# A change to a kernel

A Trainium2 kernel in raw Bass. Each change is traced through the code before it is run; then its result is given, and at the end why.

## The inputs

From the reference program:

~~~python
kernel_name = 'mk_dlrm_tower_d1_rec_r8_782db6'
~~~

The reference program's inputs, by name, type and shape:

~~~text
dense_ctx: float32 [2048, 16]
ids: int32 [2048, 32]
tbl_0: float32 [125000, 64]
tbl_1: float32 [1000, 64]
tbl_2: float32 [1000, 64]
tbl_3: float32 [1250, 64]
tbl_4: float32 [12500, 64]
tbl_5: float32 [1000, 64]
tbl_6: float32 [1250, 64]
tbl_7: float32 [12500, 64]
tbl_8: float32 [1250, 64]
tbl_9: float32 [1000, 64]
tbl_10: float32 [12500, 64]
tbl_11: float32 [1250, 64]
tbl_12: float32 [125000, 64]
tbl_13: float32 [125000, 64]
tbl_14: float32 [12500, 64]
tbl_15: float32 [12500, 64]
tbl_16: float32 [1000, 64]
tbl_17: float32 [12500, 64]
tbl_18: float32 [1000, 64]
tbl_19: float32 [1250, 64]
tbl_20: float32 [1000, 64]
tbl_21: float32 [12500, 64]
tbl_22: float32 [12500, 64]
tbl_23: float32 [1250, 64]
tbl_24: float32 [1000, 64]
tbl_25: float32 [1250, 64]
tbl_26: float32 [1000, 64]
tbl_27: float32 [1000, 64]
tbl_28: float32 [1000, 64]
tbl_29: float32 [1250, 64]
tbl_30: float32 [1000, 64]
tbl_31: float32 [1250, 64]
W_top1: float32 [544, 512]
b_top1: float32 [512]
W_top2: float32 [512, 256]
b_top2: float32 [256]
W_top3: float32 [256, 1]
L0_rec_kernels: float32 [496, 64, 64]
~~~

## The kernel

This version passes the check below. Lines that stand in the diff are not repeated here, as marked.

~~~python
from contextlib import ExitStack
import concourse.bass as bass
# ... lines 3 to 92 stand in the diff
            return ctx.enter_context(nc.sbuf_tensor(name, shape, dt))
        def pb(name, shape, dt=fp32):
# ... lines 95 to 173 stand in the diff
            nc.gpsimd.memset(ident[:], 0.0).then_inc(zeroed, 1)
# ... lines 175 to 469 stand in the diff
    from concourse.bass_utils import run_bass_kernel_spmd
# ... lines 471 to 495 stand in the diff
        "w3": np.ascontiguousarray(np.asarray(inputs["W_top3"]).reshape(H2 // P, P).T),
    }
    for f in range(F):
        arrays[f"tbl_{f}"] = np.ascontiguousarray(inputs[f"tbl_{f}"])
    nc = bacc.Bacc("TRN2", target_bir_lowering=False, num_devices=1)
    aps = {name: nc.dram_tensor(f"in_{name}", a.shape, mybir.dt.from_np(a.dtype), kind="ExternalInput").ap()
           for name, a in arrays.items()}
    out = nc.dram_tensor("out_y", (1, B), mybir.dt.float32, kind="ExternalOutput").ap()
    dlrm_tower(nc, aps["ids"], [aps[f"tbl_{f}"] for f in range(F)], aps["kmat"], aps["dense_t"],
               aps["w1"], aps["b1"], aps["w2"], aps["b2"], aps["w3"], out)
    r = run_bass_kernel_spmd(nc, [{f"in_{n}": a for n, a in arrays.items()}], core_ids=[0])
    return np.asarray(r.results[0]["out_y"]).reshape(B, 1)
~~~

## The check

Each version is built for the chip and then run in the instruction-level simulator with its race detector on. The run must end, and the outputs must be finite and agree with the reference within bounds. A version can fail by a data race, a semaphore race, a deadlock, NaN or inf, wrong values, a read of memory that it has not written, or a refusal by the build. The simulator fills memory that was never written with NaN and refuses most reads of bytes that still belong to an earlier tile.

## Change 1, to the kernel above

~~~diff
--- before.py
+++ after.py
@@ -3,90 +3,65 @@
 from concourse import mybir
 B, F, D = 2048, 32, 64
 DENSE, H1, H2 = 16, 512, 256
-HALVES = 2
-HB = B // HALVES
-NB = 512
-CH = HB // NB
-TILES = HB // 128
+P = 128
+NQ = 4
+QB = B // NQ
+TILES = QB // P
 STAGES = F // 2
+GATHERS = 2 * TILES
+GR = 4
+PR = 7
 MR = 3
-PR = 5
-P = 128
 def pair_index(i, j):
     return i * F - i * (i + 1) // 2 + j - i - 1
-def make_slots():
-    slots = []
-    for s in range(F):
-        i = F - 1 - s
-        if s % 2 == 0:
-            slots.append((s, None))
-        slots += [(s, m) for m in range(F // 2 - 1, (i + 1) // 2 - 1, -1)]
-    return slots
-SLOTS = make_slots()
-NS = len(SLOTS)
-UNITS = [(s, m) for s, m in SLOTS if m is not None]
-NU = len(UNITS)
-UNIT_OF = {}
-SLOT_OF = []
-for _k, (_s, _m) in enumerate(SLOTS):
-    if _m is not None:
-        UNIT_OF[_k] = len(SLOT_OF)
-        SLOT_OF.append(_k)
-FIRST = [[t for t, _ in SLOTS].index(s) for s in range(F)]
-UNITS_UPTO = [sum(1 for s, _ in UNITS if s <= t) for t in range(F)]
-BLOCK = 32
-BLOCKS = (NS + BLOCK - 1) // BLOCK
-ZROWS = 2 * NS
-ZIN = ZROWS + DENSE
-KC = (ZIN + P - 1) // P
-KLAST = ZIN - (KC - 1) * P
-KB = 4
-KBATCH = NU // KB
-KLEAD = 2
-KLOAD = 3
-REDUCES = NS // 2
-def block_size(b):
-    return min(BLOCK, NS - b * BLOCK)
-def first(S):
-    return S // F * NS + FIRST[S % F]
-AHEAD = 2
-TRANSPOSE_AT = {}
-STAGE_SLOT = {}
-for _G in range(AHEAD, HALVES * STAGES):
-    _k = min(first(2 * _G - 1), 12 * _G - 21) if _G < STAGES else NS - 94 + 18 * (_G - STAGES)
-    STAGE_SLOT[_G] = _k
-    for _c in range(CH):
-        TRANSPOSE_AT.setdefault(_k + _c, []).append((_G, _c))
-SPLIT_AT, STACK_AT = {}, {}
-for _G in range(AHEAD, HALVES * STAGES):
-    _k = min(max(STAGE_SLOT[_G] + 3, first(2 * _G - 3)), first(2 * _G) - 1)
-    SPLIT_AT.setdefault(_k, []).append(_G)
-    STACK_AT.setdefault(min(_k + 2, first(2 * _G)), []).append(2 * _G)
-    STACK_AT.setdefault(max(min(_k + 2, first(2 * _G)), first(2 * _G - 2)), []).append(2 * _G + 1)
-GATHERS = 2 * TILES
-GATHER_AT = {}
-for _G in range(AHEAD, HALVES * STAGES):
-    for _n in range(GATHERS):
-        _k = STAGE_SLOT[_G - 2] + CH if _G - 2 >= AHEAD else 0
-        GATHER_AT.setdefault(_k + (_n if _G >= STAGES else 0), []).append((_G, _n))
-POOL_K = 42
-def k_batches(h, k, lead):
-    if k not in UNIT_OF or UNIT_OF[k] % KB:
-        return ()
-    g = h * KBATCH + UNIT_OF[k] // KB + lead
-    return (g,) if g < HALVES * KBATCH else ()
-def units_upto(S):
-    return S // F * NU + UNITS_UPTO[S % F]
-def reduces_of_unit(g):
-    return (g // NU * NS + SLOT_OF[g % NU]) // 2 + 1
-def z_row(k, t):
-    b, kk = divmod(k, BLOCK)
-    return b * 2 * BLOCK + (kk % 2) * block_size(b) + 2 * (kk // 2) + t
+DOUBLES = []
+FIRST = []
+for _a in range(STAGES):
+    FIRST.append(len(DOUBLES))
+    DOUBLES += [(_a, _a, _m, _m) for _m in range(_a)]
+    if _a % 2:
+        DOUBLES.append((_a - 1, _a, _a - 1, _a))
+ND = len(DOUBLES)
+GROUP = 4
+NG = ND // GROUP
+QUADS = ND // 2
+BATCH = [[("u", 2 * g), ("u", 2 * g + 1)] for g in range(NG)]
+for _s, _g in enumerate((19, 22, 27, 29)):
+    BATCH[_g].append(("s", _s))
+BLOCK_ENDS = [1, 9, 17, 24, 31]
+BLOCK_OF = [sum(g > e for e in BLOCK_ENDS) for g in range(NG)]
+NB = len(BLOCK_ENDS)
+ROW = {}
+for _b in range(NB):
+    _all = [x for g in range(NG) if BLOCK_OF[g] == _b for x in BATCH[g]]
+    assert len(_all) <= 16
+    for _n, _x in enumerate(_all):
+        ROW[_x] = (_b, _n, len(_all))
+DENSE_ROW = 16
+SUMS_UPTO = [sum(1 for h in range(g + 1) for k, _ in BATCH[h] if k == "s") for g in range(NG)]
+K_LOADS = [4, 4, 8] + [16] * 7
+K_OF = [n for n, size in enumerate(K_LOADS) for _ in range(size)]
+BEFORE, AFTER = {}, {}
+for _a in range(STAGES):
+    _g = 0 if _a < 3 else min(FIRST[_a] // GROUP - (_a > 5), (4 * _a - 7) // 3)
+    BEFORE.setdefault((0, _g), []).append(("x", 0, _a))
+for _q in range(1, NQ):
+    for _n in range(H1 // P):
+        AFTER.setdefault((_q, 1 + 2 * _n), []).append(("h1", _q - 1, _n))
+    for _n in range(H2 // P):
+        AFTER.setdefault((_q, 9 + 2 * _n), []).append(("h2", _q - 1, _n))
+    AFTER.setdefault((_q, 13), []).append(("y", _q - 1, 0))
+    for _a in range(STAGES):
+        _g = (19 if _q == 1 else 32 * (_q - 1) + 10) + 7 * _a // 5
+        AFTER.setdefault(divmod(_g, NG), []).append(("x", _q, _a))
+ORDER = [e for q in range(NQ) for g in range(NG) for e in BEFORE.get((q, g), []) + AFTER.get((q, g), [])]
+PLACE = {e: n for n, e in enumerate(ORDER)}
+def z_slot(q, b):
+    return NB if b == 0 and q % 2 else b
 def dlrm_tower(nc, ids, tables, kmat, dense_t, w1, b1, w2, b2, w3, out):
-    fp32, fp32r, i32 = mybir.dt.float32, mybir.dt.float32r, mybir.dt.int32
+    fp32, i32 = mybir.dt.float32, mybir.dt.int32
     ALU = mybir.AluOpType
     ACT = mybir.ActivationFunctionType
-    z_dram = nc.dram_tensor("z_scratch", (ZROWS, B), fp32).ap()
     ctx = ExitStack()
     with ctx:
         def sb(name, shape, dt=fp32):
@@ -95,79 +70,51 @@
             return ctx.enter_context(nc.psum_tensor(name, shape, dt))
         def sem(name):
             return ctx.enter_context(nc.semaphore(name))
-        x_t = sb("x_t", [P, HALVES, STAGES, HB])
-        idx = sb("idx", [P, HALVES, F * TILES], i32)
-        gathered = sb("gathered", [P, 2, TILES, 2, D])
-        x_high = sb("x_high", [P, HB], fp32r)
-        x_low = sb("x_low", [P, HB], fp32r)
-        x_split = sb("x_split", [P, 4, HB], fp32r)
-        k_raw = sb("k_raw", [P, 2, KB * P])
-        k_high = sb("k_high", [P, 4, KB * P], fp32r)
-        k_low = sb("k_low", [P, 4, KB * P], fp32r)
-        prod = sb("prod", [P, PR, HB])
-        z_out = sb("z_out", [P, 2, NB])
+        k_sb = sb("k_sb", [P, ND, P])
+        x_t = sb("x_t", [P, 2, STAGES, QB])
+        gathered = sb("gathered", [P, GR, TILES, 2, D])
+        prod = sb("prod", [P, PR, 2, QB])
+        z_sb = sb("z_sb", [P, NB + 1, QB])
+        w1_sb = sb("w1_sb", [P, NB, H1])
+        w2_sb = sb("w2_sb", [P, H1 // P, H2])
+        h1_sb = sb("h1_sb", [P, H1 // P, QB])
+        h2_sb = sb("h2_sb", [P, H2 // P, QB])
+        y_sb = sb("y_sb", [1, QB])
+        idx = sb("idx", [P, NQ * F * TILES], i32)
         ident = sb("ident", [P, P])
-        sel = sb("sel", [P, 2 * BLOCK - 2])
+        sel = sb("sel", [P, 62])
         b1_sb = sb("b1_sb", [P, H1 // P])
         b2_sb = sb("b2_sb", [P, H2 // P])
         w3_sb = sb("w3_sb", [P, H2 // P])
-        room = x_t[:, 0, :, :].rearrange("p a b -> p (a b)")
-        at = [0]
-        def take(n):
-            at[0] += n
-            assert at[0] <= STAGES * HB
-            return room[:, at[0] - n:at[0]]
-        w1_sb = take(KC * H1).rearrange("p (k n) -> p k n", k=KC)
-        w2_sb = take(H1 // P * H2).rearrange("p (k n) -> p k n", k=H1 // P)
-        z_sb = take(2 * KC * NB).rearrange("p (r k n) -> p r k n", r=2, k=KC)
-        h1_sb = take(2 * (H1 // P) * NB).rearrange("p (r k n) -> p r k n", r=2, k=H1 // P)
-        h2_sb = take(2 * (H2 // P) * NB).rearrange("p (r k n) -> p r k n", r=2, k=H2 // P)
-        y_sb = gathered[0:1, :, :, :, :].rearrange("p a t f d -> p (a t f d)")[:, 0:B]
-        m_ps = pb("m_ps", [P, MR, HB])
-        acc = pb("acc", [P, NB])
-        tr = pb("tr", [P, NB])
+        m_ps = pb("m_ps", [P, MR, 2, QB])
+        acc = pb("acc", [P, QB])
+        tr = pb("tr", [P, QB])
+        zeroed = sem("zeroed")
         consts_ready = sem("consts_ready")
-        zeroed = sem("zeroed")
         sel_zeroed = sem("sel_zeroed")
         idx_loaded = sem("idx_loaded")
-        stage_gathered = [sem(f"stage_gathered{r}") for r in range(2)]
-        transposed = sem("transposed")
-        xt_ready = sem("xt_ready")
-        split_loaded = [sem(f"split_loaded{r}") for r in range(4)]
-        x_high_ready = sem("x_high_ready")
-        x_ready = sem("x_ready")
-        k_loaded = [sem(f"k_loaded{r}") for r in range(2)]
-        k_high_ready = sem("k_high_ready")
-        k_ready = sem("k_ready")
-        k_ready_pool = sem("k_ready_pool")
+        k_loaded = [sem(f"k_loaded{n}") for n in range(len(K_LOADS))]
+        small_loaded = sem("small_loaded")
+        weights_loaded = sem("weights_loaded")
+        dense_loaded = sem("dense_loaded")
+        stage_gathered = [sem(f"stage_gathered{r}") for r in range(GR)]
+        tr_filled = sem("tr_filled")
+        tr_kept = sem("tr_kept")
         unit_done = sem("unit_done")
         prod_ready = sem("prod_ready")
         reduced = sem("reduced")
-        z_ready = sem("z_ready")
-        z_stored = [sem(f"z_stored{r}") for r in range(2)]
-        small_loaded = sem("small_loaded")
-        weights_loaded = sem("weights_loaded")
-        z_loaded = [sem(f"z_loaded{r}") for r in range(2)]
+        summed = sem("summed")
+        z_kept = sem("z_kept")
+        h1_summed = sem("h1_summed")
         h1_ready = sem("h1_ready")
+        h2_summed = sem("h2_summed")
         h2_ready = sem("h2_ready")
         y_summed = sem("y_summed")
         y_ready = sem("y_ready")
         y_stored = sem("y_stored")
-        MLP = B // NB
-        STORES = [len(range(r, BLOCKS, 2)) for r in range(2)]
-        h1_summed = sem("h1_summed")
-        h2_summed = sem("h2_summed")
-        def h1_ps(c, n):
-            return m_ps[:, n // 2, (n % 2) * NB:(n % 2 + 1) * NB]
-        def h2_ps(c, n):
-            return m_ps[:, 2, n * NB:(n + 1) * NB]
-        def y_ps(c):
-            return tr[0:1, :]
-        def wait_k(engine, g):
-            if g < POOL_K:
-                engine.wait_ge(k_ready, g + 1)
-            else:
-                engine.wait_ge(k_ready_pool, g - POOL_K + 1)
+        LAST = NQ - 1
+        def place(what, q, n):
+            return PLACE[what, q, n] + 1
         block = ctx.enter_context(nc.Block())
         @block.gpsimd
         def _(pool):
@@ -175,295 +122,211 @@
             pool.wait_ge(zeroed, 1)
             nc.gpsimd.affine_select(out=ident[:], in_=ident[:], compare_op=ALU.not_equal, fill=1.0,
                                     base=0, pattern=[[-1, P]], channel_multiplier=1).then_inc(consts_ready, 1)
-            pool.dma_start(idx[:], ids.rearrange("h p n -> p h n")).then_inc(idx_loaded, 16)
             pool.wait_ge(idx_loaded, 16)
-            def gather(G, n):
-                h, a = divmod(G, STAGES)
-                t, f = divmod(n, 2)
-                if n == 0 and G >= 2:
-                    pool.wait_ge(transposed, (G - 1) * CH)
-                col = (2 * a + f) * TILES + t
-                nc.gpsimd.indirect_dma_start(
-                    out=gathered[:, a % 2, t, f, :], out_offset=None, in_=tables[2 * (STAGES - 1 - a) + f],
-                    in_offset=bass.IndirectOffsetOnAxis(ap=idx[:, h, col:col + 1], axis=0),
-                ).then_inc(stage_gathered[a % 2], 16)
-            def split_k(g):
-                pool.wait_ge(k_high_ready, g + 1)
-                nc.gpsimd.tensor_tensor(k_low[:, g % 4, :], k_raw[:, g % 2, :],
-                                        k_high[:, g % 4, :].bitcast(fp32), ALU.subtract).then_inc(k_ready_pool, 1)
-            for G in range(AHEAD):
+            for G in range(NQ * STAGES):
+                q, a = divmod(G, STAGES)
+                if G >= GR:
+                    pool.wait_ge(tr_filled, place("x", *divmod(G - GR, STAGES)))
                 for n in range(GATHERS):
-                    gather(G, n)
-            for h in range(HALVES):
-                for k in range(NS):
-                    for g in k_batches(h, k, KLEAD):
-                        if g >= POOL_K:
-                            split_k(g)
-                    for G, n in GATHER_AT.get(h * NS + k, ()):
-                        gather(G, n)
+                    t, f = divmod(n, 2)
+                    col = ((q * STAGES + a) * 2 + f) * TILES + t
+                    nc.gpsimd.indirect_dma_start(
+                        out=gathered[:, G % GR, t, f, :], out_offset=None, in_=tables[2 * (STAGES - 1 - a) + f],
+                        in_offset=bass.IndirectOffsetOnAxis(ap=idx[:, col:col + 1], axis=0),
+                    ).then_inc(stage_gathered[G % GR], 16)
         @block.sync
         def _(sp):
+            sp.dma_start(idx[:], ids).then_inc(idx_loaded, 16)
+            at = 0
+            for n, size in enumerate(K_LOADS):
+                sp.dma_start(k_sb[:, at:at + size, :], kmat[:, at * P:(at + size) * P].rearrange("p (d n) -> p d n", n=P)).then_inc(k_loaded[n], 16)
+                at += size
             sp.dma_start(b1_sb[:], b1).then_inc(small_loaded, 16)
             sp.dma_start(b2_sb[:], b2).then_inc(small_loaded, 16)
             sp.dma_start(w3_sb[:], w3).then_inc(small_loaded, 16)
-            def load_weights():
-                sp.wait_ge(x_ready, STAGES)
-                sp.wait_ge(reduced, REDUCES)
-                sp.wait_ge(prod_ready, NU)
-                sp.dma_start(w1_sb[:, 0:KC - 1, :], w1[0:(KC - 1) * P, :].rearrange("(k p) n -> p k n", p=P)).then_inc(weights_loaded, 16)
-                sp.dma_start(w1_sb[0:KLAST, KC - 1, :], w1[(KC - 1) * P:ZIN, :]).then_inc(weights_loaded, 16)
-                sp.dma_start(w2_sb, w2.rearrange("(k p) n -> p k n", p=P)).then_inc(weights_loaded, 16)
-            def load_z(c):
-                if c >= 2:
-                    sp.wait_ge(h1_summed, (c - 1) * (H1 // P))
-                if c % CH == 0:
-                    for r in range(2):
-                        sp.wait_ge(z_stored[r], (c // CH + 1) * STORES[r] * 64)
-                cols = slice(c * NB, (c + 1) * NB)
-                sp.dma_start(z_sb[:, c % 2, 0:KC - 1, :],
-                             z_dram[0:(KC - 1) * P, cols].rearrange("(k p) n -> p k n", p=P)).then_inc(z_loaded[c % 2], 16)
-                sp.dma_start(z_sb[0:KLAST - DENSE, c % 2, KC - 1, :], z_dram[(KC - 1) * P:ZROWS, cols]).then_inc(z_loaded[c % 2], 16)
-                sp.dma_start(z_sb[KLAST - DENSE:KLAST, c % 2, KC - 1, :], dense_t[:, cols]).then_inc(z_loaded[c % 2], 16)
-            for h in range(HALVES):
-                def load_k(g):
-                    if g >= 2:
-                        wait_k(sp, g - 2)
-                    kb = g % KBATCH
-                    for half in range(2):
-                        sp.dma_start(k_raw[half * D:half * D + D, g % 2, :],
-                                     kmat[:, kb * KB * P:(kb + 1) * KB * P]).then_inc(k_loaded[g % 2], 16)
-                def stack_x(S):
-                    a, lo, r = S // 2, (F - 1 - S) % 2 * D, S % 4
-                    if S >= 4:
-                        sp.wait_ge(unit_done, units_upto(S - 4))
-                    sp.wait_ge(x_ready, a + 1)
-                    sp.dma_start(x_split[0:D, r, :].bitcast(fp32), x_high[lo:lo + D, :].bitcast(fp32)).then_inc(split_loaded[r], 16)
-                    sp.dma_start(x_split[D:P, r, :].bitcast(fp32), x_low[lo:lo + D, :].bitcast(fp32)).then_inc(split_loaded[r], 16)
-                def store_z(b):
-                    sp.wait_ge(z_ready, h * BLOCKS + b + 1)
-                    n = block_size(b)
-                    for g in range(4):
-                        row = b * 2 * BLOCK + (g // 2) * n
-                        col = h * HB + (g % 2) * NB
-                        sp.dma_start(z_dram[row:row + n, col:col + NB],
-                                     z_out[g * BLOCK:g * BLOCK + n, b % 2, :]).then_inc(z_stored[b % 2], 16)
-                if h == 0:
-                    for kb in range(KLOAD):
-                        load_k(kb)
-                    for S in range(2 * AHEAD):
-                        stack_x(S)
-                for k in range(NS):
-                    if h and k == NS // 2:
-                        load_weights()
-                        load_z(0)
-                        load_z(1)
-                    for S in STACK_AT.get(h * NS + k, ()):
-                        stack_x(S)
-                    for g in k_batches(h, k, KLOAD):
-                        load_k(g)
-                    if k % BLOCK == 6 and k > BLOCK:
-                        store_z(k // BLOCK - 1)
-                store_z(BLOCKS - 1)
-            for c in range(2, MLP):
-                load_z(c)
-            sp.wait_ge(y_ready, MLP)
-            sp.dma_start(out, y_sb).then_inc(y_stored, 16)
-            sp.wait_ge(y_stored, 16)
+            sp.dma_start(w1_sb[:], w1.rearrange("(k p) n -> p k n", p=P)).then_inc(weights_loaded, 16)
+            sp.dma_start(w2_sb[:], w2.rearrange("(k p) n -> p k n", p=P)).then_inc(weights_loaded, 16)
+            for q in range(NQ):
+                sp.wait_ge(z_kept, q * NB + 1)
+                sp.dma_start(z_sb[DENSE_ROW:DENSE_ROW + DENSE, z_slot(q, 0), :],
+                             dense_t[:, q * QB:(q + 1) * QB]).then_inc(dense_loaded, 16)
+                if q:
+                    sp.wait_ge(tr_kept, place("y", q - 1, 0))
+                    sp.dma_start(out[:, (q - 1) * QB:q * QB], y_sb[:]).then_inc(y_stored, 16)
+            sp.wait_ge(y_ready, 1)
+            sp.dma_start(out[:, LAST * QB:NQ * QB], y_sb[:]).then_inc(y_stored, 16)
+            sp.wait_ge(y_stored, 16 * NQ)
         @block.scalar
         def _(act):
-            def keep_xt(G, c):
-                act.wait_ge(transposed, G * CH + c + 1)
-                nc.scalar.activation(x_t[:, G // STAGES, G % STAGES, c * NB:(c + 1) * NB], tr[:], ACT.Copy).then_inc(xt_ready, 1)
-            for G in range(AHEAD):
-                for c in range(CH):
-                    keep_xt(G, c)
-            for h in range(HALVES):
-                def split_k(g):
-                    act.wait_ge(k_loaded[g % 2], 32 * (g // 2 + 1))
-                    if g >= 4:
-                        act.wait_ge(unit_done, KB * (g - 3))
-                    nc.scalar.activation(k_high[:, g % 4, :], k_raw[:, g % 2, :], ACT.Copy).then_inc(k_high_ready, 1)
-                def split_x(G):
-                    for S in (2 * G - 2, 2 * G - 1) if G else ():
-                        act.wait_ge(split_loaded[S % 4], 32 * (S // 4 + 1))
-                    act.wait_ge(xt_ready, (G + 1) * CH)
-                    nc.scalar.activation(x_high[:], x_t[:, G // STAGES, G % STAGES, :], ACT.Copy).then_inc(x_high_ready, 1)
-                def keep_z(b):
-                    act.wait_ge(reduced, h * REDUCES + (b * BLOCK + block_size(b)) // 2)
-                    if h or b >= 2:
-                        act.wait_ge(z_stored[b % 2], h * (64 * STORES[b % 2]) + 64 * (b // 2))
-                    nc.scalar.activation(z_out[:, b % 2, :], acc[:], ACT.Copy).then_inc(z_ready, 1)
-                if h == 0:
-                    split_x(0)
-                    for g in range(KLEAD):
-                        split_k(g)
-                    split_x(1)
-                for k in range(NS):
-                    for G, c in TRANSPOSE_AT.get(h * NS + k, ()):
-                        keep_xt(G, c)
-                    for G in SPLIT_AT.get(h * NS + k, ()):
-                        split_x(G)
-                    for g in k_batches(h, k, KLEAD):
-                        split_k(g)
-                    if k % BLOCK == 3 and k > BLOCK:
-                        keep_z(k // BLOCK - 1)
-                keep_z(BLOCKS - 1)
+            def keep_x(q, a):
+                act.wait_ge(tr_filled, place("x", q, a))
+                if q >= 2 and a == 0:
+                    act.wait_ge(prod_ready, (q - 1) * ND)
+                    act.wait_ge(reduced, (q - 1) * QUADS)
+                    act.wait_ge(summed, (q - 1) * 4)
+                nc.scalar.activation(x_t[:, q % 2, a, :], tr[:], ACT.Copy).then_inc(tr_kept, 1)
+            def keep_h1(q, n):
+                act.wait_ge(tr_filled, place("h1", q, n))
+                nc.scalar.activation(h1_sb[:, n, :], tr[:], ACT.Relu, bias=b1_sb[:, n:n + 1]).then_inc(tr_kept, 1)
+            def keep_h2(q, n):
+                act.wait_ge(tr_filled, place("h2", q, n))
+                nc.scalar.activation(h2_sb[:, n, :], tr[:], ACT.Relu, bias=b2_sb[:, n:n + 1]).then_inc(tr_kept, 1)
+            def keep_y(q):
+                act.wait_ge(tr_filled, place("y", q, 0))
+                if q:
+                    act.wait_ge(y_stored, 16 * q)
+                nc.scalar.activation(y_sb[:], tr[0:1, :], ACT.Copy).then_inc(tr_kept, 1)
+            def keep(what, q, n):
+                if what == "x":
+                    keep_x(q, n)
+                elif what == "h1":
+                    keep_h1(q, n)
+                elif what == "h2":
+                    keep_h2(q, n)
+                else:
+                    keep_y(q)
+            def keep_z(q, g):
+                b = BLOCK_OF[g]
+                act.wait_ge(reduced, q * QUADS + 2 * (g + 1))
+                if SUMS_UPTO[g]:
+                    act.wait_ge(summed, q * 4 + SUMS_UPTO[g])
+                nc.scalar.activation(z_sb[:, z_slot(q, b), :], acc[:], ACT.Copy).then_inc(z_kept, 1)
             act.wait_ge(small_loaded, 48)
-            def keep_h1(c):
-                if c >= 2:
-                    act.wait_ge(h2_summed, (c - 1) * (H2 // P))
-                for n in range(H1 // P):
-                    act.wait_ge(h1_summed, c * (H1 // P) + n + 1)
-                    last = nc.scalar.activation(h1_sb[:, c % 2, n, :], h1_ps(c, n), ACT.Relu,
-                                                bias=b1_sb[:, n:n + 1])
-                    last.then_inc(h1_ready, 1)
-            def keep_h2(c):
-                if c >= 2:
-                    act.wait_ge(y_summed, c - 1)
-                for n in range(H2 // P):
-                    act.wait_ge(h2_summed, c * (H2 // P) + n + 1)
-                    nc.scalar.activation(h2_sb[:, c % 2, n, :], h2_ps(c, n), ACT.Relu,
-                                         bias=b2_sb[:, n:n + 1]).then_inc(h2_ready, 1)
-            keep_h1(0)
-            for c in range(MLP):
-                if c + 1 < MLP:
-                    keep_h1(c + 1)
-                keep_h2(c)
+            for q in range(NQ):
+                for g in range(NG):
+                    for what in BEFORE.get((q, g), ()):
+                        keep(*what)
+                    if g - 1 in BLOCK_ENDS:
+                        keep_z(q, g - 1)
+                    if g == 0 and q:
+                        keep_z(q - 1, NG - 1)
+                    for what in AFTER.get((q, g), ()):
+                        keep(*what)
+            keep_z(LAST, NG - 1)
+            for n in range(H1 // P):
+                act.wait_ge(h1_summed, n + 1)
+                nc.scalar.activation(h1_sb[:, n, :], m_ps[:, n // 2, n % 2, :], ACT.Relu,
+                                     bias=b1_sb[:, n:n + 1]).then_inc(h1_ready, 1)
+            for n in range(H2 // P):
+                act.wait_ge(h2_summed, n + 1)
+                nc.scalar.activation(h2_sb[:, n, :], m_ps[:, 2, n, :], ACT.Relu,
+                                     bias=b2_sb[:, n:n + 1]).then_inc(h2_ready, 1)
+            act.wait_ge(y_summed, 1)
+            act.wait_ge(y_stored, 16 * LAST)
+            nc.scalar.activation(y_sb[:], tr[0:1, :], ACT.Copy).then_inc(y_ready, 1)
         @block.vector
         def _(dve):
             nc.vector.memset(sel[:], 0.0).then_inc(sel_zeroed, 1)
             dve.wait_ge(sel_zeroed, 1)
-            nc.vector.memset(sel[0:D, BLOCK - 2:BLOCK - 1], 1.0).then_inc(consts_ready, 1)
-            nc.vector.memset(sel[D:P, BLOCK - 1:BLOCK], 1.0).then_inc(consts_ready, 1)
-            for h in range(HALVES):
-                def split_k(g):
-                    dve.wait_ge(k_high_ready, g + 1)
-                    nc.vector.tensor_tensor(k_low[:, g % 4, :], k_raw[:, g % 2, :],
-                                            k_high[:, g % 4, :].bitcast(fp32), ALU.subtract).then_inc(k_ready, 1)
-                def split_x(G):
-                    dve.wait_ge(x_high_ready, G + 1)
-                    nc.vector.tensor_tensor(x_low[:], x_t[:, G // STAGES, G % STAGES, :],
-                                            x_high[:].bitcast(fp32), ALU.subtract).then_inc(x_ready, 1)
-                if h == 0:
-                    split_x(0)
-                    for g in range(KLEAD):
-                        split_k(g)
-                    split_x(1)
-                for k in range(NS):
-                    if k in UNIT_OF:
-                        u, m = h * NU + UNIT_OF[k], SLOTS[k][1]
-                        dve.wait_ge(unit_done, u + 1)
-                        if u >= PR:
-                            dve.wait_ge(reduced, reduces_of_unit(u - PR))
-                        nc.vector.tensor_tensor(prod[:, u % PR, :], m_ps[:, u % MR, :],
-                                                x_t[:, h, STAGES - 1 - m, :], ALU.mult).then_inc(prod_ready, 1)
-                        for g in k_batches(h, k, KLEAD):
-                            if g < POOL_K:
-                                split_k(g)
-                    for G in SPLIT_AT.get(h * NS + k, ()):
-                        split_x(G)
-            for c in range(MLP):
-                dve.wait_ge(y_summed, c + 1)
-                nc.vector.tensor_copy(y_sb[0:1, c * NB:(c + 1) * NB], y_ps(c)).then_inc(y_ready, 1)
+            nc.vector.memset(sel[0:D, 30:31], 1.0).then_inc(consts_ready, 1)
+            nc.vector.memset(sel[D:P, 31:32], 1.0).then_inc(consts_ready, 1)
+            for q in range(NQ):
+                for d in range(ND):
+                    p, (_, _, u0, u1) = q * ND + d, DOUBLES[d]
+                    dve.wait_ge(unit_done, p + 1)
+                    if p >= PR:
+                        dve.wait_ge(reduced, (p - PR) // 2 + 1)
+                    if u0 == u1:
+                        other = x_t[:, q % 2, u0, :].unsqueeze(1).to_broadcast([P, 2, QB])
+                    else:
+                        other = x_t[:, q % 2, u0:u1 + 1, :]
+                    nc.vector.tensor_tensor(prod[:, p % PR, :, :], m_ps[:, p % MR, :, :], other, ALU.mult).then_inc(prod_ready, 1)
         @block.tensor
         def _(pe):
             pe.wait_ge(consts_ready, 3)
-            def transpose(G, c):
-                if c == 0:
-                    pe.wait_ge(stage_gathered[G % 2], (G // 2 + 1) * GATHERS * 16)
-                if G or c:
-                    pe.wait_ge(xt_ready, G * CH + c)
-                for t in range(NB // P):
-                    last = nc.tensor.transpose(
-                        tr[:, t * P:(t + 1) * P],
-                        gathered[:, G % 2, c * (NB // P) + t, :, :].rearrange("p f d -> p (f d)"), ident[:])
-                last.then_inc(transposed, 1)
-            for G in range(AHEAD):
-                for c in range(CH):
-                    transpose(G, c)
-            for h in range(HALVES):
-                def multiply(k):
-                    u, s = h * NU + UNIT_OF[k], SLOTS[k][0]
-                    if u % KB == 0:
-                        wait_k(pe, u // KB)
-                    if SLOTS[k - 1] != (s, SLOTS[k][1] + 1):
-                        pe.wait_ge(split_loaded[s % 4], h * (32 * F // 4) + 32 * (s // 4 + 1))
-                    if u >= MR:
-                        pe.wait_ge(prod_ready, u - MR + 1)
-                    cols = slice((u % KB) * P, (u % KB + 1) * P)
-                    for part, k_part in enumerate((k_high, k_low)):
-                        for c in range(CH):
-                            last = nc.tensor.matmul(m_ps[:, u % MR, c * NB:(c + 1) * NB], k_part[:, u // KB % 4, cols],
-                                                    x_split[:, s % 4, c * NB:(c + 1) * NB],
-                                                    start=(part == 0), stop=(part == 1))
-                    last.then_inc(unit_done, 1)
-                def reduce(t):
-                    b, q = divmod(t, BLOCK // 2)
-                    if q == 0:
-                        if h or b:
-                            pe.wait_ge(z_ready, h * BLOCKS + b)
-                    for k in (2 * t, 2 * t + 1):
-                        s, m = SLOTS[k]
-                        if m is None:
-                            pe.wait_ge(xt_ready, (h * STAGES + s // 2 + 1) * CH)
-                            data = x_t[:, h, s // 2, :]
-                        else:
-                            pe.wait_ge(prod_ready, h * NU + UNIT_OF[k] + 1)
-                            data = prod[:, (h * NU + UNIT_OF[k]) % PR, :]
-                        for c in range(CH):
-                            g = (k % 2) * 2 + c
-                            last = nc.tensor.matmul(acc[g * BLOCK:(g + 1) * BLOCK, :],
-                                                    sel[:, BLOCK - 2 - 2 * q:2 * BLOCK - 2 - 2 * q],
-                                                    data[:, c * NB:(c + 1) * NB],
-                                                    start=(q == 0), stop=(q == block_size(b) // 2 - 1))
-                    last.then_inc(reduced, 1)
-                for k in range(NS):
-                    for G, c in TRANSPOSE_AT.get(h * NS + k, ()):
-                        transpose(G, c)
-                    if k in UNIT_OF:
-                        multiply(k)
-                    if k % 2 == 0 and k > 2:
-                        reduce(k // 2 - 2)
-                reduce(REDUCES - 2)
-                reduce(REDUCES - 1)
-            pe.wait_ge(weights_loaded, 48)
-            pe.wait_ge(small_loaded, 48)
-            pe.wait_ge(prod_ready, HALVES * NU)
-            pe.wait_ge(z_ready, HALVES * BLOCKS)
-            pe.wait_ge(xt_ready, HALVES * CH * STAGES)
-            def layer1(c):
-                pe.wait_ge(z_loaded[c % 2], 48 * (c // 2 + 1))
-                for n in range(H1 // P):
-                    if c:
-                        pe.wait_ge(h1_ready, (c - 1) * (H1 // P) + n + 1)
-                    for kc in range(KC):
-                        rows = P if kc < KC - 1 else KLAST
-                        last = nc.tensor.matmul(h1_ps(c, n), w1_sb[0:rows, kc, n * P:(n + 1) * P],
-                                                z_sb[0:rows, c % 2, kc, :], start=(kc == 0), stop=(kc == KC - 1))
-                    last.then_inc(h1_summed, 1)
-            def layer2(c):
-                pe.wait_ge(h1_ready, (c + 1) * (H1 // P))
-                for n in range(H2 // P):
-                    if c:
-                        pe.wait_ge(h2_ready, (c - 1) * (H2 // P) + n + 1)
-                    for kc in range(H1 // P):
-                        last = nc.tensor.matmul(h2_ps(c, n), w2_sb[:, kc, n * P:(n + 1) * P],
-                                                h1_sb[:, c % 2, kc, :], start=(kc == 0), stop=(kc == H1 // P - 1))
-                    last.then_inc(h2_summed, 1)
-            def layer3(c):
-                pe.wait_ge(h2_ready, (c + 1) * (H2 // P))
-                if c >= 1:
-                    pe.wait_ge(y_ready, c)
-                for kc in range(H2 // P):
-                    last = nc.tensor.matmul(y_ps(c), w3_sb[:, kc:kc + 1], h2_sb[:, c % 2, kc, :],
-                                            start=(kc == 0), stop=(kc == H2 // P - 1))
-                last.then_inc(y_summed, 1)
-            layer1(0)
-            for c in range(MLP):
-                if c + 1 < MLP:
-                    layer1(c + 1)
-                layer2(c)
-                layer3(c)
+            def free_tr(what, q, n):
+                if PLACE[what, q, n]:
+                    pe.wait_ge(tr_kept, PLACE[what, q, n])
+            def transpose(q, a):
+                G = q * STAGES + a
+                pe.wait_ge(stage_gathered[G % GR], (G // GR + 1) * GATHERS * 16)
+                free_tr("x", q, a)
+                for t in range(TILES):
+                    last = nc.tensor.transpose(tr[:, t * P:(t + 1) * P],
+                                               gathered[:, G % GR, t, :, :].rearrange("p f d -> p (f d)"), ident[:])
+                last.then_inc(tr_filled, 1)
+            def layer1(q, n, to, done):
+                for b in range(NB):
+                    last = nc.tensor.matmul(to, w1_sb[:, b, n * P:(n + 1) * P], z_sb[:, z_slot(q, b), :],
+                                            start=(b == 0), stop=(b == NB - 1))
+                last.then_inc(done, 1)
+            def layer2(n, to, done):
+                for c in range(H1 // P):
+                    last = nc.tensor.matmul(to, w2_sb[:, c, n * P:(n + 1) * P], h1_sb[:, c, :],
+                                            start=(c == 0), stop=(c == H1 // P - 1))
+                last.then_inc(done, 1)
+            def layer3(to, done):
+                for c in range(H2 // P):
+                    last = nc.tensor.matmul(to, w3_sb[:, c:c + 1], h2_sb[:, c, :],
+                                            start=(c == 0), stop=(c == H2 // P - 1))
+                last.then_inc(done, 1)
+            def fill(what, q, n):
+                if what == "x":
+                    transpose(q, n)
+                    return
+                free_tr(what, q, n)
+                if what == "h1":
+                    if n == 0:
+                        pe.wait_ge(weights_loaded, 32)
+                        pe.wait_ge(z_kept, (q + 1) * NB)
+                        pe.wait_ge(dense_loaded, 16 * (q + 1))
+                    layer1(q, n, tr[:], tr_filled)
+                elif what == "h2":
+                    pe.wait_ge(tr_kept, place("h1", q, H1 // P - 1))
+                    layer2(n, tr[:], tr_filled)
+                else:
+                    pe.wait_ge(tr_kept, place("h2", q, H2 // P - 1))
+                    layer3(tr[0:1, :], tr_filled)
+            def multiply(q, d):
+                p, (a0, a1, _, _) = q * ND + d, DOUBLES[d]
+                if q == 0:
+                    pe.wait_ge(k_loaded[K_OF[d]], 16)
+                if d == 0 or a1 != DOUBLES[d - 1][1]:
+                    pe.wait_ge(tr_kept, place("x", q, a1))
+                if p >= MR:
+                    pe.wait_ge(prod_ready, p - MR + 1)
+                nc.tensor.matmul(m_ps[:, p % MR, 0, :], k_sb[0:D, d, :], x_t[0:D, q % 2, a0, :], start=True, stop=True)
+                nc.tensor.matmul(m_ps[:, p % MR, 1, :], k_sb[D:P, d, :], x_t[D:P, q % 2, a1, :],
+                                 start=True, stop=True).then_inc(unit_done, 1)
+            def reduce(q, g):
+                if g == 0 or g - 1 in BLOCK_ENDS:
+                    done = q * NB + BLOCK_OF[g]
+                    if done:
+                        pe.wait_ge(z_kept, done)
+                for kind, n in BATCH[g]:
+                    b, row, rows = ROW[kind, n]
+                    if kind == "u":
+                        pe.wait_ge(prod_ready, q * ND + 2 * n + 2)
+                    else:
+                        pe.wait_ge(tr_kept, place("x", q, 4 * n + 3))
+                    for c in range(4):
+                        data = prod[:, (q * ND + 2 * n + c // 2) % PR, c % 2, :] if kind == "u" else x_t[:, q % 2, 4 * n + c, :]
+                        last = nc.tensor.matmul(acc[c * 32:c * 32 + 32, :], sel[:, 30 - 2 * row:62 - 2 * row], data,
+                                                start=(row == 0), stop=(row == rows - 1))
+                    last.then_inc(reduced if kind == "u" else summed, 1)
+            for q in range(NQ):
+                for g in range(NG):
+                    for what in BEFORE.get((q, g), ()):
+                        fill(*what)
+                    for d in range(GROUP * g, GROUP * (g + 1)):
+                        multiply(q, d)
+                    if g:
+                        reduce(q, g - 1)
+                    elif q:
+                        reduce(q - 1, NG - 1)
+                    for what in AFTER.get((q, g), ()):
+                        fill(*what)
+            reduce(LAST, NG - 1)
+            pe.wait_ge(dense_loaded, 16 * NQ)
+            pe.wait_ge(z_kept, NQ * NB)
+            for n in range(H1 // P):
+                layer1(LAST, n, m_ps[:, n // 2, n % 2, :], h1_summed)
+            pe.wait_ge(h1_ready, H1 // P)
+            for n in range(H2 // P):
+                layer2(n, m_ps[:, 2, n, :], h2_summed)
+            pe.wait_ge(h2_ready, H2 // P)
+            pe.wait_ge(tr_kept, len(ORDER))
+            layer3(tr[0:1, :], y_summed)
 def kernel(**inputs):
     import numpy as np
     import concourse.bacc as bacc
@@ -471,25 +334,30 @@
     ids = np.asarray(inputs["ids"])
     k_in = np.asarray(inputs["L0_rec_kernels"])
     w1_in = np.asarray(inputs["W_top1"])
-    ids_l = ids.reshape(HALVES, TILES, P, STAGES, 2)[:, :, :, ::-1, :].transpose(0, 2, 3, 4, 1)
-    k_l = np.zeros((D, NU, 2, D), k_in.dtype)
-    w1_l = np.zeros((ZIN, H1), w1_in.dtype)
-    for k, (s, m) in enumerate(SLOTS):
-        i = F - 1 - s
-        if m is None:
-            w1_l[z_row(k, 0)], w1_l[z_row(k, 1)] = w1_in[i - 1], w1_in[i]
-            continue
+    ids_l = ids.reshape(NQ, TILES, P, STAGES, 2)[:, :, :, ::-1, :].transpose(2, 0, 3, 4, 1)
+    k_l = np.zeros((P, ND, P), k_in.dtype)
+    w1_l = np.zeros((NB, P, H1), w1_in.dtype)
+    for d, (a0, a1, u0, u1) in enumerate(DOUBLES):
+        b, row, _ = ROW["u", d // 2]
+        for half, (a, u) in enumerate(((a0, u0), (a1, u1))):
+            i = 2 * (STAGES - 1 - a) + half
+            for t in range(2):
+                j = 2 * (STAGES - 1 - u) + t
+                if i == j or (u0 != u1 and t == half):
+                    continue
+                p = pair_index(min(i, j), max(i, j))
+                k_l[half * D:half * D + D, d, t * D:t * D + D] = k_in[p] if i < j else k_in[p].T
+                w1_l[b, 32 * ((d % 2) * 2 + half) + 2 * row + t] = w1_in[F + p]
+    for a in range(STAGES):
+        b, row, _ = ROW["s", a // 4]
         for t in range(2):
-            if 2 * m + t > i:
-                p = pair_index(i, 2 * m + t)
-                k_l[:, UNIT_OF[k], t, :] = k_in[p]
-                w1_l[z_row(k, t)] = w1_in[F + p]
-    w1_l[ZROWS:] = w1_in[w1_in.shape[0] - DENSE:]
+            w1_l[b, 32 * (a % 4) + 2 * row + t] = w1_in[2 * (STAGES - 1 - a) + t]
+    w1_l[0, DENSE_ROW:DENSE_ROW + DENSE] = w1_in[w1_in.shape[0] - DENSE:]
     arrays = {
-        "ids": np.ascontiguousarray(ids_l).reshape(HALVES, P, F * TILES),
-        "kmat": k_l.reshape(D, NU * P),
+        "ids": np.ascontiguousarray(ids_l).reshape(P, NQ * F * TILES),
+        "kmat": k_l.reshape(P, ND * P),
         "dense_t": np.ascontiguousarray(np.asarray(inputs["dense_ctx"]).T),
-        "w1": w1_l,
+        "w1": w1_l.reshape(NB * P, H1),
         "b1": np.ascontiguousarray(np.asarray(inputs["b_top1"]).reshape(H1 // P, P).T),
         "w2": np.ascontiguousarray(inputs["W_top2"]),
         "b2": np.ascontiguousarray(np.asarray(inputs["b_top2"]).reshape(H2 // P, P).T),
~~~

### Trace

**Step 1. The hunks in order.**
- Constants: halves of 1024 become NQ=4 quarters of QB=512. DOUBLES, BATCH, BLOCK_OF, ROW, K_LOADS, BEFORE/AFTER, ORDER and PLACE replace the slot tables. NB now means 5 z blocks.
- Buffers: k_sb is resident, x_t gets two quarter slots, and gathered (4), prod (7) and z_sb (6) are rings. The weights get their own space. z_dram and the fp32r splits go. PSUM holds m_ps [3,2,512], acc and tr.
- Semaphores: tr_filled/tr_kept, summed, z_kept, dense_loaded and ten k_loaded are new.
- Pool: gathers. SP: loads, dense rows, output stores. ScalarE: every `keep`. VectorE: products. TensorE: fills, multiplies, reduces, MLP.
- Host: the layouts of ids, kmat and w1.

**Step 2. Space.** SBUF bytes per partition: k_sb 65536, x_t 65536, gathered 8192, prod 28672, z_sb 12288, w1 10240, w2 4096, h1 8192, h2 4096, y 2048, idx 2048, ident 512, sel 248, small ones 32. The sum is 211740 at most. The Trainium skill's SBUF page gives about 208 KiB usable, which is 212992. Some 1250 bytes remain, and rounding the few small tensors up to 32 bytes costs under 100. PSUM: 12288+2048+2048 = 16384, exactly eight banks.

**Step 3. Tables.** The stages contribute a doubles, plus one for odd a: 120+8 = 128 = ND, so NG=32 and QUADS=64. FIRST = 0,0,2,4,8,12,18,24,32,40,50,60,72,84,98,112. Block sizes are 4, 16, 16, 14+2, 14+2, all ≤16. K_LOADS sums to 4+4+8+112=128.

**Step 4. Is each x filled before the multiply that waits for it?** For q=0, BEFORE groups are 0,0,0,1,2,3,3,5,7,9,11,12,13,15,16,17. First uses are FIRST//4 = 0,0,0,1,2,3,4,6,8,10,12,15,18,21,24,28. BEFORE runs ahead of the multiplies of the same group, so ties are fine. For q=1 the fills sit at 19+7a//5, that is 19 to 40. Stage 10 lands at (1,1) against use at group 12, and stage 15 at (1,8) against 28. q=2 runs from 42 to 63, q=3 from 74 to 95. Stage order is monotone, so Pool's `tr_filled` wait on G-4 never points forward.

**Step 5. The tr handshake.** PE does BEFORE, multiply, reduce, AFTER. ScalarE does BEFORE, keep_z, AFTER. ORDER is BEFORE+AFTER. All three walk the same sequence, and each entry adds one to tr_filled and one to tr_kept. Entry n is filled after `tr_kept >= n` and read after `tr_filled >= n+1`, so writes and reads of that bank alternate.

**Step 6. Can the prod and m_ps rings lock?** In group g the last multiply, p=4g+3, needs prod_ready 4g+1, so VectorE must do p=4g. That needs reduced ≥ (4g-7)//2+1 = 2g-3. reduce(g-2) has already run, giving 2g-2. Then reduce(g-1) needs product 4g-1, whose demand is 2g-3 as well. At a quarter edge the indices continue: 128 products, 64 reduces. Slot p%7 is rewritten only after the whole pair holding p-7 is reduced. m_ps slot p%3 is rewritten after prod_ready p-2, which covers p-3.

**Step 7. acc.** Row 0 opens each of the four quadrants and the last row closes them. `s` batches sit at groups 19, 22, 27, 29, never first or last in a block. `sel[:, 30-2row:62-2row]` stays within 0..62 for rows 0..15, placing ones in columns 2row and 2row+1. All 32 outputs per quadrant are written, so block 0's unused rows are zeros, not NaN. keep_z waits for reduced and summed. PE opens the next block only after `pe.wait_ge(z_kept, done)`: group 2 of q=0 waits for 1, group 0 of q=1 for 5. ScalarE keeps that last block at (1,0), before PE needs it at (1,1).

**Step 8. Does the two-row-tile multiply collide?** The halves use rows 0:64 and 64:128, so they are different row tiles. The PSUM page forbids those sharing a bank at once. Their outputs are m_ps[...,0,:] and [...,1,:], 2 KiB each, hence different banks. The TensorE page says matmuls complete in program order, so one unit_done on the second half covers both.

**Step 9. z_sb and dense.** Layer 1 of q=0 runs at (1,1),(1,3),(1,5),(1,7). Block 0 of q=1 is kept at (1,2), but into slot 5. Block 1 is rewritten at (1,10), after reduced counts that follow those matmuls on PE. The dense DMA writes rows 16:32 after z_kept ≥ 5q+1, later than the copy it overlays. Could two dense DMAs share the count? The one for q=1 needs z_kept 6, which needs reduce(1,1) at (1,2). PE passed `dense_loaded` 16 at (1,1) before that. The counts stay unambiguous.

**Step 10. x_t reuse.** keep_x(2,0) at (1,10) waits for prod_ready 128, reduced 64 and summed 4, which cover every VectorE and PE reader of q=0. Those counts are reached by (1,0), so no cycle forms. VectorE has no wait of its own on x_t, but unit_done follows PE's `tr_kept` wait for a1, and u0, u1 ≤ a1.

**Step 11. MLP and output.** h1_sb is rewritten in the next quarter only after a tr fill that follows layer 2 on PE. y_sb: keep_y(1) waits 16, keep_y(2) 32, the last copy 48. SP stores once per quarter and ends at 64. w3_sb has no direct PE wait. ScalarE passes `small_loaded` 48 before any keep, and PE waits on tr_kept before layer 3, which closes it. The final layer 1 writes m_ps after reduce(LAST,31) has waited for all 512 products. ScalarE reads a bank only after its own count, while PE writes other banks. The final tr write waits for len(ORDER).

**Step 12. Semaphores with several DMAs.** stage_gathered takes 8×16=128 per stage and is waited at full multiples. Refills wait for the transpose that consumed it. Small and weight loads are waited at their totals, and each k load owns a semaphore.

**Step 13. Values.** ids col ((q·16+a)·2+f)·4+t matches the transpose (P,q,a,f,t), and table 2(15-a)+f matches the reversed stages. For i<j, K contracts x_i, as before; for i>j the transpose yields the same pair. The 120 cross doubles give four pairs each and the 8 self doubles two each: 480+16=496, all pairs. Row 32·(2(d%2)+half)+2row+t matches `c` in reduce. Dense weights on block 0 rows 16:32 are clear of u rows 0..7. Full fp32 replaces the fp32r split, so precision is no concern.

**Step 14. Operands.** VectorE takes one PSUM input and one SBUF input, all starting at partition 0. The stride-0 middle dimension is a plain step. Pool touches no PSUM. The helpers `unsqueeze` and `to_broadcast` have definitions out of view, but their use is ordinary.

**Step 15. Weighing.** No fault was found. The riskiest new access is the reuse of x_t by keep_x(2,0), closed by `act.wait_ge(prod_ready, (q - 1) * ND)` with its two neighbours. The remaining doubt is the narrow SBUF margin and the builder's view of the broadcast. The forecast is a pass.

Verdict before the run: it passes the check (chance of passing: 88 in 100).

### Result

The version passed the check. It also gave the right result on a Trainium2 chip.

## Why change 1 passed

A near version deadlocked:

~~~text
DeadlockException: Deadlock detected!
simulate(): machine quiescent with 9 timeline(s) still parked — deadlock:
  Core 0: PE waits for PL, PL waits for PE.
  Core 0: PE is stuck at I-4147 (EventSemaphore, just before kernel.py:245): stage_gathered2 (Sem119) is 512 and must be >= 640. PL I-507 (DMACopy, kernel.py:133) would add 16, but comes 1 instruction after I-506, where PL is stuck; 95 more instructions would add to it.
  Core 0: PL is stuck at I-506 (RegisterMove, just before kernel.py:133): tr_filled (Sem121) is 16 and must be >= 18. PE I-4151 (Matmult, kernel.py:245) would add 1, but comes 4 instructions after I-4147, where PE is stuck; 68 more instructions would add to it.
[cut]
~~~

From that version to this one:

~~~diff
--- before.py
+++ after.py
@@ -44,5 +44,5 @@
 BEFORE, AFTER = {}, {}
 for _a in range(STAGES):
-    _g = 0 if _a < 3 else FIRST[_a] // GROUP - (_a > 5)
+    _g = 0 if _a < 3 else min(FIRST[_a] // GROUP - (_a > 5), (4 * _a - 7) // 3)
     BEFORE.setdefault((0, _g), []).append(("x", 0, _a))
 for _q in range(1, NQ):
~~~

Pool gathers strictly by G, and from G=4 on it first waits for the transpose of G-4. PE transposes in ORDER. The easiest break is an ORDER that puts a next-quarter stage ahead of a first-quarter one numbered four or more below it; this rule comes from the code.

Here `min(FIRST[_a] // GROUP - (_a > 5), (4 * _a - 7) // 3)` puts stages 11 to 15 of q=0 at groups 12, 13, 15, 16, 17, all before q=1 starts at 19. PE therefore takes the stages in Pool's order.

Without the `min`, stages 13, 14 and 15 stood at groups 20, 23 and 27, while q=1 stages 0, 1 and 2 stood at 19, 20 and 21. PE had filled 13+3 = 16 entries when it reached G=18, which needs `stage_gathered2` at (18 // 4 + 1) * 128 = 640; the message shows 512. Pool, before gathering G=18, waited for the transpose of G=14. That entry was seventeenth from zero in ORDER, hence "tr_filled (Sem121) is 16 and must be >= 18". PE reaches G=14 only after G=18, so each waited for the other. The four-slot ring could not hold a stage taken that early.

The trace in hindsight. The forecast was right. Step 4 decided it: it listed the q=0 groups up to 17 and q=1 from 19, then closed Pool's wait with "Stage order is monotone". The near version's message confirms that the order matters. Strict order is more than the ring needs: there G=16 went ahead of G=13 without harm, and G=18 ahead of G=14 locked. Step 14 rested on `unsqueeze` and `to_broadcast`, whose definitions are not printed, and Step 2 left a narrow SBUF margin. The result settles both: the build accepted the broadcast and the allocation. The correct chip run agrees.

To carry over. When one engine refills a small ring in a fixed order and another consumes it from a computed schedule, write out the consumer's order across the boundary between passes. Check that no later item overtakes one whose consumption its own refill waits for.
